# A change to a kernel

A Trainium2 kernel in Tile for eight cores. Each change is traced through the code before it is run; then its result is given, and at the end why.

## The inputs

From the reference program:

~~~python
kernel_name = 'mk_hybrid_d1_jaxref_r8_86414c'
~~~

The reference program's inputs, by name, type and shape, before any split over the cores:

~~~text
L0_attn_a_x: bfloat16 [4, 1024, 256]
L0_attn_a_q_w: bfloat16 [256, 256]
L0_attn_a_q_b: bfloat16 [256]
L0_attn_a_k_w: bfloat16 [256, 256]
L0_attn_a_k_b: bfloat16 [256]
L0_attn_a_v_w: bfloat16 [256, 256]
L0_attn_a_v_b: bfloat16 [256]
L0_attn_a_o_w: bfloat16 [256, 256]
L0_attn_a_o_b: bfloat16 [256]
L0_attn_b_Wq: bfloat16 [256, 256]
L0_attn_b_bq: bfloat16 [256]
L0_attn_b_Wk: bfloat16 [256, 256]
L0_attn_b_bk: bfloat16 [256]
L0_attn_b_Wv: bfloat16 [256, 256]
L0_attn_b_bv: bfloat16 [256]
L0_attn_b_Wo: bfloat16 [256, 256]
L0_attn_b_bo: bfloat16 [256]
L0_ffn_sw1: bfloat16 [2, 256, 176]
L0_ffn_sb1: bfloat16 [2, 176]
L0_ffn_sw2: bfloat16 [2, 176, 256]
L0_ffn_sb2: bfloat16 [2, 256]
L0_ffn_rw1: bfloat16 [32, 256, 176]
L0_ffn_rb1: bfloat16 [32, 176]
L0_ffn_rw2: bfloat16 [32, 176, 256]
L0_ffn_rb2: bfloat16 [32, 256]
L0_ffn_router_w: bfloat16 [256, 32]
L0_ffn_router_b: bfloat16 [32]
~~~

## The kernel

This version passes the check below.

~~~python
import numpy as np
import ml_dtypes
import concourse.bass as bass
import concourse.tile as tile
from concourse import mybir
BF = mybir.dt.bfloat16
F32 = mybir.dt.float32
AF = mybir.ActivationFunctionType
OP = mybir.AluOpType
AX = mybir.AxisListType
NT = 44
GROUPS = ((0,), (1,), (2,), (3,))
ORDER = tuple((L, g) for L in range(2) for g in range(len(GROUPS)))
NEG = -1.0e30
BIG = 3.0e38
def input_shard_spec():
    return {"L0_attn_a_x": (("core_a", "core_b"), None, None)}
class Slots:
    def __init__(self):
        self.t = 0
        self.work = {}
        self.ready = {}
        self.busy_m = False
        self.f_until = 0
        self.p_until = 0
        self.pool_until = 0
    def at(self, dt, ph, fn):
        self.work.setdefault(self.t + dt, {}).setdefault(ph, []).append(fn)
    def mark(self, key, dt):
        self.ready[key] = self.t + dt
    def ok(self, key):
        return self.ready.get(key, 1 << 30) <= self.t
    def drive(self, procs, until=1 << 30):
        idle = 0
        while (procs or self.work) and self.t < until:
            for p in list(procs):
                try:
                    next(p)
                except StopIteration:
                    procs.remove(p)
            cur = self.work.get(self.t, {})
            idle = 0 if cur else idle + 1
            assert idle < 100, "no progress"
            for ph in range(8):
                for fn in cur.get(ph, ()):
                    fn()
            self.work.pop(self.t, None)
            self.t += 1
def _consts():
    bf = ml_dtypes.bfloat16
    loc = np.arange(512)
    half, r = loc // 64, loc % 64
    kk = np.arange(128)
    maskb = np.where(kk[None, :] <= kk[:, None], 0.0, NEG).astype(np.float32)
    feac = np.zeros((2, 16, 4, 2, 128), np.float32)
    fear = np.zeros((2, 16, 512), np.float32)
    for c in range(2):
        own = 128 * half + 64 * c + r
        par = 128 * half + 64 * (1 - c) + r
        lim_own = half
        lim_par = half + (1 if c == 0 else 0)
        for s, (key, lim) in enumerate(((own, lim_own), (par, lim_par))):
            k4 = key.reshape(4, 128)
            feac[c, 0, :, s, :] = (k4 // 256) * 256
            feac[c, 1, :, s, :] = k4 % 256
            for i in range(1, 9):
                feac[c, 1 + i, :, s, :] = lim.reshape(4, 128) == i
        fear[c, 0] = -((own // 256) * 256)
        fear[c, 1] = -(own % 256)
        for i in range(1, 9):
            fear[c, 1 + i] = np.where(half < i, NEG, 0.0)
    fsel = np.zeros((16, 2, 2, 128), np.float32)
    for hh in range(4):
        for f in range(10):
            for L in range(2):
                if f >= 2:
                    fsel[f, L, :, 32 * hh + 19 + f] = 1.0
                elif L == 0:
                    fsel[f, L, 0, 32 * hh + 16 + f] = 1.0
                    fsel[f, L, 1, 32 * hh + 18 + f] = 1.0
    cst = np.zeros((128, 4), np.float32)
    for hh in range(4):
        cst[32 * hh + 18 : 32 * hh + 21, 0] = 1.0
        cst[32 * hh + 16 : 32 * hh + 18, 1] = 1.0
        cst[32 * hh + 20, 2] = 1.0
    ident = np.eye(128, dtype=np.float32)
    bsel = np.zeros((128, 2, 128), np.float32)
    for p in range(128):
        bsel[p, p // 64, 32 * ((p % 64) // 16) + p % 16] = 1.0
    sel = np.zeros((128, 128), np.float32)
    for p in range(128):
        sel[p // 4, p] = 1.0
    return dict(
        maskqk=maskb.astype(bf),
        maskkq=np.ascontiguousarray(maskb.T).astype(bf),
        feac=feac.reshape(2, 16, 1024).astype(bf),
        fear=fear.astype(bf),
        fsel=fsel.reshape(16, 512).astype(bf),
        cst=cst,
        ident=ident.astype(bf),
        sel=sel.astype(bf),
        bsel=bsel.reshape(128, 256).astype(bf),
    )
def kernel(tc, ins, outs):
    nc = tc.nc
    out = outs[0]
    K = _consts()
    dr = {k: nc.inline_tensor(v, name="cst_" + k) for k, v in K.items()}
    pid_sp = nc.sync.partition_id()
    c_sp = pid_sp % 2
    pid_v = nc.vector.partition_id()
    from contextlib import ExitStack
    with ExitStack() as st:
        W = st.enter_context(tc.sbuf_pool(name="w", bufs=1))
        P = st.enter_context(tc.sbuf_pool(name="p", bufs=1))
        WK = st.enter_context(tc.sbuf_pool(name="wk", bufs=2))
        HP = st.enter_context(tc.sbuf_pool(name="hp", bufs=8))
        PS = st.enter_context(tc.psum_pool(name="ps", bufs=2))
        PM = st.enter_context(tc.psum_pool(name="pm", bufs=2))
        PE2 = st.enter_context(tc.psum_pool(name="pe2", bufs=2))
        PY = st.enter_context(tc.psum_pool(name="py", bufs=1))
        PO = st.enter_context(tc.psum_pool(name="po", bufs=1))
        def ps(shape, dt=F32):
            return PS.tile(shape, dt, name="s", tag="s")
        xv = ins["L0_attn_a_x"][0].rearrange("(m h s r) d -> s h r m d", m=4, h=2, s=2, r=64)
        NG = range(len(GROUPS))
        n_of = [len(ms) for ms in GROUPS]
        xa = [P.tile([128, 4, 256], BF, name=f"xa{s}") for s in range(2)]
        xb = [[xa[s][:, GROUPS[g][0] : GROUPS[g][0] + n_of[g], :] for s in range(2)] for g in NG]
        def xload(m0, m1):
            for s in range(2):
                idx = c_sp if s == 0 else 1 - c_sp
                if m1 - m0 == 1:
                    nc.sync.dma_start(out=xa[s][:, m0, :], in_=xv[bass.ds(idx, 1), :, :, m0, :][0])
                    continue
                for h in range(2):
                    nc.sync.dma_start(
                        out=xa[s][64 * h : 64 * h + 64, m0:m1, :],
                        in_=xv[bass.ds(idx, 1), h, :, m0:m1, :][0],
                    )
        def const(name, shape, dt, dyn=False, eng=None):
            t = W.tile(shape, dt, name="k_" + name)
            src = dr[name][bass.ds(c_sp, 1), :, :][0] if dyn else dr[name][:, :]
            (eng or nc.sync).dma_start(out=t[:], in_=src)
            return t
        I = lambda n: ins["L0_" + n]
        def wload(name, eng, perm=False):
            t = W.tile([128, 2, 256], BF, name="raw_" + name)
            pat = "(p k) c -> p k c" if perm else "(k p) c -> p k c"
            eng.dma_start(out=t[:], in_=I(name)[:, :].rearrange(pat, p=128))
            return t
        def bcast_load(ap, n, name):
            t = W.tile([128, n], BF, name=name)
            nc.sync.dma_start(out=t[:], in_=ap.unsqueeze(0).broadcast_to([128, n]))
            return t
        pads = {}
        for n in ("WCa", "WRa", "WCb", "WRb"):
            pads[n] = W.tile([128, 2, 4, 4, 32], BF, name=n)
        feac = W.tile([128, 1024], BF, name="feac")
        fear = W.tile([128, 512], BF, name="fear")
        fsel = W.tile([128, 512], BF, name="fsel")
        for t in (fsel, feac, fear):
            nc.vector.memset(t[:], 0.0)
        raw = {}
        warm = W.tile([128, 4], F32, name="warm")
        xload(0, 1)
        ident = const("ident", [128, 128], BF, eng=nc.scalar)
        for n in ("attn_a_q_w", "attn_a_k_w", "attn_a_v_w"):
            raw[n] = wload(n, nc.scalar)
        cst = const("cst", [128, 4], F32)
        bsel = const("bsel", [128, 256], BF)
        bb = W.tile([128, 4, 2], BF, name="bb")
        for i, n in enumerate(("attn_a_q_b", "attn_a_k_b", "attn_b_bk", "attn_b_bq")):
            nc.sync.dma_start(out=bb[:, i, :], in_=I(n)[:].rearrange("(k p) -> p k", p=128))
        nc.sync.dma_start(out=fsel[0:16, :], in_=dr["fsel"][:, :])
        nc.sync.dma_start(out=feac[0:16, :], in_=dr["feac"][bass.ds(c_sp, 1), :, :][0])
        nc.sync.dma_start(out=fear[0:16, :], in_=dr["fear"][bass.ds(c_sp, 1), :, :][0])
        nhalf = W.tile([128, 4], F32, name="nhalf")
        nc.gpsimd.memset(nhalf[:], -0.5)
        for n in ("WCa", "WRa"):
            nc.gpsimd.memset(pads[n][:], 0.0)
        nc.vector.memset(warm[:], 0.0)
        nc.scalar.activation(warm[:], warm[:], AF.Exp)
        maskqk = const("maskqk", [128, 128], BF)
        xload(1, 4)
        biasp = W.tile([128, 4, 4], F32, name="biasp")
        def mkbias():
            bp = ps([128, 2, 4, 2])
            for gg in range(2):
                nc.tensor.matmul(
                    bp[:, gg], bsel[:, 128 * gg : 128 * gg + 128], bb[:].rearrange("p i k -> p (i k)"),
                    start=(gg == 0), stop=True, skip_group_check=True,
                )
            bo = biasp[:].rearrange("p i (k gg) -> p gg i k", gg=2)
            for i, (sc, col) in enumerate(((0.25, 0), (1.0, 1), (0.25, 2), (1.0, 3))):
                nc.vector.tensor_scalar(
                    out=bo[:, :, i], in0=bp[:, :, i], scalar1=sc, scalar2=cst[:, col : col + 1], op0=OP.mult, op1=OP.add
                )
        maskkq = const("maskkq", [128, 128], BF)
        raw["attn_a_o_w"] = wload("attn_a_o_w", nc.sync)
        rw = W.tile([128, 2, 32], BF, name="rw")
        nc.sync.dma_start(out=rw[:], in_=I("ffn_router_w")[:, :].rearrange("(p k) c -> p k c", p=128))
        sel = const("sel", [128, 128], BF)
        vbc = W.tile([128, 2, 2], BF, name="vbc")
        for i, n in enumerate(("attn_a_v_b", "attn_b_bv")):
            nc.sync.dma_start(out=vbc[:, i, :], in_=I(n)[:].rearrange("(k p) -> p k", p=128))
        obb = [bcast_load(I("attn_a_o_b")[:], 256, "oba"), bcast_load(I("attn_b_bo")[:], 256, "obb")]
        W1 = W.tile([128, 2, 32, 176], BF, name="W1")
        W1f = W1[:].rearrange("p k e h -> p k (e h)")
        def W1R(t):
            return 128, lambda k: W1f[:, k, t : t + 44 * 127 + 1 : 44]
        W1s = W.tile([128, 2, 2, 176], BF, name="W1s")
        W2 = W.tile([128, NT, 256], BF, name="W2")
        W2s = W.tile([128, 3, 256], BF, name="W2s")
        B2 = W.tile([34, 256], BF, name="B2")
        nc.sync.dma_start(out=W1s[:], in_=I("ffn_sw1")[:, :, :].rearrange("e (p k) h -> p e k h", p=128))
        nc.sync.dma_start(out=W2s[:, 0:2, :], in_=I("ffn_sw2")[:, 0:128, :].rearrange("e p d -> p e d"))
        for e in range(2):
            nc.sync.dma_start(out=W2s[48 * e : 48 * e + 48, 2, :], in_=I("ffn_sw2")[e, 128:176, :])
        w0s = W.tile([128, 2, 176], BF, name="w0s")
        w0r = W.tile([128, 32], BF, name="w0r")
        w0 = W.tile([128, 32, 176], BF, name="w0")
        nc.sync.dma_start(out=w0s[:], in_=I("ffn_sw1")[:, 0, :].unsqueeze(0).broadcast_to([128, 2, 176]))
        nc.sync.dma_start(out=w0r[:], in_=I("ffn_router_w")[0, :].unsqueeze(0).broadcast_to([128, 32]))
        nc.sync.dma_start(out=B2[0:32, :], in_=I("ffn_rb2")[:, :])
        nc.sync.dma_start(out=B2[32:34, :], in_=I("ffn_sb2")[:, :])
        W1r = W.tile([128, 32, 2, 176], BF, name="W1r")
        for q in range(4):
            nc.sync.dma_start(
                out=W1r[:, 8 * q : 8 * q + 8, :, :].rearrange("p e k h -> p e (k h)"),
                in_=I("ffn_rw1")[8 * q : 8 * q + 8, :, :].rearrange("e (p k) h -> p e (k h)", p=128),
            )
            nc.sync.dma_start(
                out=w0[:, 8 * q : 8 * q + 8, :],
                in_=I("ffn_rw1")[8 * q : 8 * q + 8, 0, :].unsqueeze(0).broadcast_to([128, 8, 176]),
            )
        w2v = I("ffn_rw2")[:, :, :].rearrange("e h d -> (e h) d").rearrange("(p t) d -> p t d", t=NT)
        def load2():
            for tq in range(4):
                nc.sync.dma_start(out=W2[:, 11 * tq : 11 * tq + 11, :], in_=w2v[:, 11 * tq : 11 * tq + 11, :])
            for n in ("attn_b_Wq", "attn_b_Wk", "attn_b_Wv"):
                raw[n] = wload(n, nc.sync, perm=True)
            raw["attn_b_Wo"] = wload("attn_b_Wo", nc.sync)
        def transpose_w(n, perm=True):
            tps = ps([128, 2, 256], BF)
            for k in range(2):
                for o in range(2):
                    src = raw[n][:, o, k::2] if perm else raw[n][:, o, 128 * k : 128 * k + 128]
                    nc.tensor.transpose(tps[:, k, 128 * o : 128 * o + 128], src, ident[:])
            return tps
        def padded(src, scale, name, eng):
            t = pads[name]
            if name[2] == "b":
                nc.gpsimd.memset(t[:], 0.0)
            if eng is nc.scalar:
                for k in range(2):
                    nc.scalar.activation(
                        t[:, k, :, :, 0:16].rearrange("p g h d -> p (g h) d"),
                        src[:, k, :].rearrange("p (c d) -> p c d", d=16), AF.Copy, scale=scale,
                    )
                return t
            for k in range(2):
                (eng or nc.vector).tensor_scalar(
                    out=t[:, k, :, :, 0:16].rearrange("p g h d -> p (g h) d"),
                    in0=src[:, k, :].rearrange("p (c d) -> p c d", d=16),
                    scalar1=scale, scalar2=None, op0=OP.mult,
                )
            return t
        def plain(src, name):
            t = W.tile([128, 2, 256], BF, name=name)
            nc.scalar.copy(t[:], src[:])
            return t
        WC, WR, WV, WO = [None, None], [None, None], [None, None], [None, None]
        eps = 1e-5
        S = Slots()
        def ln_a(tiles):
            n = len(tiles)
            mv = WK.tile([128, n, 2], F32, name=f"mv{n}", bufs=3)
            for i, t in enumerate(tiles):
                bs = WK.tile([128, 6], F32, name="bs")
                nc.vector.bn_stats(out=bs[:], in_=t)
                nc.vector.bn_aggr(out=mv[:, i, :], in_=bs[:])
            rs = WK.tile([128, n], F32, name=f"rs{n}", bufs=3)
            nc.gpsimd.tensor_scalar(out=rs[:], in0=mv[:, :, 1], scalar1=eps, scalar2=0.0, op0=OP.add, op1=OP.add)
            nc.gpsimd.tensor_tensor(out=rs[:], in0=rs[:], in1=nhalf[:, 0:n], op=OP.pow)
            return mv, rs
        def ln_b(tiles, mvrs, one=False):
            mv, rs = mvrs
            xns = []
            for i, t in enumerate(tiles):
                xn = WK.tile([128, 256], BF, name="xn", bufs=6)
                nc.vector.tensor_scalar(
                    out=xn[:], in0=t, scalar1=mv[:, i, 0:1], scalar2=rs[:, i : i + 1],
                    op0=OP.subtract, op1=OP.mult,
                )
                if one:
                    nc.vector.memset(xn[:, 0:1], 1.0)
                xns.append(xn)
            return xns
        def ln_stats(tiles, one=False):
            return ln_b(tiles, ln_a(tiles), one)
        def fill(cnt):
            if S.f_until >= S.t + 5:
                return
            t = ps([128, 512])
            for _ in range(cnt):
                nc.tensor.matmul(t[:], ident[:], feac[:, 0:512], start=True, stop=True, skip_group_check=True)
        def ln_turn(xns, dst, copy=None):
            for i, xn in enumerate(xns):
                tp = ps([128, 2, 128], BF)
                for k in range(2):
                    nc.tensor.transpose(tp[:, k, :], xn[:, k::2], ident[:])
                (copy or nc.vector.tensor_copy)(dst[:, :, 128 * i : 128 * i + 128], tp[:])
        def ln_slots(tiles, dst, d, one=False):
            box = []
            S.at(0, 5, lambda: box.extend(ln_stats(tiles, one)))
            S.at(d, 5, lambda: ln_turn(box, dst))
        RT = [P.tile([128, 4, 4, 128], BF, name=f"RT{L}") for L in range(2)]
        CT = [P.tile([128, 4, 4, 2, 128], BF, name=f"CT{L}") for L in range(2)]
        V = [P.tile([128, 4, 2, 16, 17], BF, name=f"V{L}") for L in range(2)]
        NM = [P.tile([128, 4, 32], BF, name=f"NM{i}") for i in range(4)]
        nmi = [0]
        def proj_qd(L, g, qd, xO, xP):
            m0, n = GROUPS[g][0], n_of[g]
            crp = ps([128, 384])
            cpf = crp[:, 0:256]
            cp = cpf.rearrange("p (m s k) -> p m s k", m=n, s=2)
            rp = crp[:, 256:384]
            for k in range(2):
                for s, xs in enumerate((xO, xP)):
                    nc.tensor.matmul(
                        cp[:, :, s, :], WC[L][:, k, qd, :, :].rearrange("p h d -> p (h d)"), xs[:, k, :],
                        start=(k == 0 and s == 0), stop=(k == 1), skip_group_check=True,
                    )
            nc.tensor.matmul(
                cpf, fsel[:, 256 * L : 256 * L + 128], feac[:, 256 * m0 : 256 * (m0 + n)],
                start=False, stop=True, skip_group_check=True,
            )
            for k in range(2):
                nc.tensor.matmul(
                    rp, WR[L][:, k, qd, :, :].rearrange("p h d -> p (h d)"), xO[:, k, :],
                    start=False, stop=False, skip_group_check=True,
                )
            nc.tensor.matmul(
                rp, fsel[:, 256 * L + 128 : 256 * L + 256], fear[:, 128 * m0 : 128 * (m0 + n)], start=False, stop=True,
                skip_group_check=True,
            )
            nc.scalar.activation(
                CT[L][:, qd, m0 : m0 + n].rearrange("p m s k -> p (m s k)"), cpf,
                AF.Identity, bias=biasp[:, 2 * L, qd : qd + 1],
            )
            nc.scalar.activation(
                RT[L][:, qd, m0 : m0 + n, :].rearrange("p m q -> p (m q)"), rp,
                AF.Identity, bias=biasp[:, 2 * L + 1, qd : qd + 1],
            )
        def proj_v(L, g, i, xO, xP):
            m = GROUPS[g][i]
            vp = ps([128, 2, 256])
            for s, xs in enumerate((xO, xP)):
                for k in range(2):
                    nc.tensor.matmul(
                        vp[:, s, :], xs[:, k, 128 * i : 128 * i + 128], WV[L][:, k, :],
                        start=(s == 0 and k == 0), stop=(k == 1), skip_group_check=True,
                    )
            nc.scalar.copy(
                V[L][:, m, :, :, 0:16].rearrange("p s h d -> p (s h) d"),
                vp[:].rearrange("p s (h d) -> p (s h) d", d=16),
            )
        def project(L, g, xO, xP):
            for qd in range(4):
                S.at(0, 5, lambda qd=qd: proj_qd(L, g, qd, xO, xP))
                S.mark(("proj", L, g, qd), 1)
                S.p_until = S.t + 2
                yield
                if qd == 0:
                    for i in range(n_of[g]):
                        S.at(0, 5, lambda i=i: proj_v(L, g, i, xO, xP))
                        S.mark(("v", L, g), 1)
                        yield
        RM = {}
        mcount, ecount = [0], [0]
        def mbank():
            mcount[0] += 1
            if S.t >= S.f_until and mcount[0] % 3 == 0:
                return PY.tile([128, 512], F32, name="y", tag="y")
            return PM.tile([128, 512], F32, name="m", tag="m")
        def ebank():
            ecount[0] += 1
            if S.t >= S.f_until and S.t >= S.p_until and ecount[0] % 3 == 0:
                return ps([128, 512])
            return PE2.tile([128, 512], F32, name="e", tag="e")
        def max_pair(L, g, qd, m, ch, pair, box):
            nch = 1 if m < 2 else 2
            ncols = min(256 * (m + 1) - 512 * ch, 512)
            hs = (2 * pair, 2 * pair + 1)
            tiles = {}
            def mms():
                for hh in hs:
                    tiles[hh] = mbank()
                    nc.tensor.matmul(
                        tiles[hh][:, 0:ncols],
                        RT[L][32 * hh : 32 * hh + 32, qd, m, :],
                        CT[L][32 * hh : 32 * hh + 32, qd, 2 * ch : 2 * ch + ncols // 256].rearrange("p m s k -> p (m s k)"),
                        start=True, stop=True, skip_group_check=True,
                    )
            def red():
                if "mx" not in box:
                    box["mx"] = WK.tile([128, 4, nch], F32, name=f"mx{nch}", bufs=4)
                for hh in hs:
                    if ch == nch - 1:
                        nc.tensor.matmul(
                            tiles[hh][:, ncols - 256 : ncols - 128], ident[:], maskqk[:],
                            start=False, stop=True, skip_group_check=True,
                        )
                for hh in hs:
                    nc.vector.tensor_reduce(
                        out=box["mx"][:, hh, ch : ch + 1], in_=tiles[hh][:, 0:ncols], axis=AX.X, op=OP.max
                    )
            S.at(0, 0, mms)
            S.at(0, 1, red)
        def max_done(L, g, qd, i, box):
            m = GROUPS[g][i]
            def neg():
                nm = NM[nmi[0] % 4]
                nmi[0] += 1
                box["nm"] = nm
                mx = box["mx"]
                if m < 2:
                    nc.vector.tensor_scalar(
                        out=nm[:, :, 20], in0=mx[:, :, 0], scalar1=-1.0, scalar2=None, op0=OP.mult
                    )
                else:
                    nc.vector.tensor_reduce(out=nm[:, :, 20], in_=mx[:], axis=AX.X, op=OP.max, negate=True)
            def turn():
                if i == 0:
                    RM[L, g, qd] = WK.tile([128, 256], BF, name="rm", bufs=4)
                tp = ps([128, 128], BF)
                nc.tensor.transpose(tp[:], box["nm"][:].rearrange("p h d -> p (h d)"), ident[:])
                nc.vector.tensor_tensor(
                    out=RM[L, g, qd][:, 128 * i : 128 * i + 128], in0=RT[L][:, qd, m, :], in1=tp[:], op=OP.add
                )
            S.at(0, 1, neg)
            S.at(1, 5, turn)
        def proc_max():
            for L, g in ORDER:
                for qd in range(4):
                    while not S.ok(("proj", L, g, qd)):
                        S.busy_m = False
                        yield
                    S.busy_m = True
                    for i, m in enumerate(GROUPS[g]):
                        box = {}
                        nch = 1 if m < 2 else 2
                        for ch in range(nch):
                            for j in range(2):
                                max_pair(L, g, qd, m, ch, S.t % 2, box)
                                if ch == nch - 1 and j == 1:
                                    max_done(L, g, qd, i, box)
                                    if i == n_of[g] - 1:
                                        S.mark(("rm", L, g, qd), 2)
                                yield
            S.busy_m = False
        def exp_units(g):
            ms = GROUPS[g]
            units, cur, used = [], [], 0
            for km in range(ms[-1] + 1):
                i0 = next(i for i, m in enumerate(ms) if m >= km)
                nq = 128 * (len(ms) - i0)
                if used + 2 * nq > 512:
                    units.append(cur)
                    cur, used = [], 0
                cur.append((km, i0, nq, used))
                used += 2 * nq
            units.append(cur)
            return units
        def exp_pair(L, g, qd, unit, pair, ob):
            ms = GROUPS[g]
            hs = (2 * pair, 2 * pair + 1)
            total = unit[-1][3] + 2 * unit[-1][2]
            tiles, pts = {}, {}
            def mms():
                for hh in hs:
                    tiles[hh] = ebank()
                st = True
                for km, i0, nq, c0 in unit:
                    for s in range(2):
                        for hh in hs:
                            nc.tensor.matmul(
                                tiles[hh][:, c0 + s * nq : c0 + (s + 1) * nq],
                                CT[L][32 * hh : 32 * hh + 32, qd, km, s, :],
                                RM[L, g, qd][32 * hh : 32 * hh + 32, 128 * i0 : 128 * i0 + nq],
                                start=st, stop=True, skip_group_check=True,
                            )
                        st = False
            def ex():
                for km, i0, nq, c0 in unit:
                    if km in ms:
                        for hh in hs:
                            nc.tensor.matmul(
                                tiles[hh][:, c0 : c0 + 128], ident[:], maskkq[:], start=False, stop=True,
                                skip_group_check=True,
                            )
                for hh in hs:
                    pts[hh] = WK.tile([128, 512], BF, name=f"P{hh}", tag=f"P{hh}", bufs=3)
                    nc.scalar.activation(pts[hh][:, 0:total], tiles[hh][:, 0:total], AF.Exp)
            def pv():
                if not ob:
                    ob.append(PO.tile([128, 512], F32, name="o", tag="o"))
                    ob.append(True)
                for hh in hs:
                    h = 4 * qd + hh
                    for km, i0, nq, c0 in unit:
                        for i in range(i0, len(ms)):
                            for s in range(2):
                                c = c0 + s * nq + 128 * (i - i0)
                                nc.tensor.matmul(
                                    ob[0][:, 68 * i + 17 * hh : 68 * i + 17 * hh + 17], pts[hh][:, c : c + 128], V[L][:, km, s, h, :],
                                    start=ob[1], stop=True, skip_group_check=True,
                                )
                                ob[1] = False
            S.at(0, 0, mms)
            S.at(0, 1, ex)
            S.at(1, 3, pv)
        def norm(qd, ob, on, n):
            oq = ob[0][:, 0 : 68 * n].rearrange("p (i h d) -> p i h d", i=n, h=4)
            rec = WK.tile([128, n, 4, 1], F32, name=f"rec{n}")
            nc.vector.reciprocal(rec[:], oq[:, :, :, 16:17])
            nc.vector.tensor_tensor(
                out=on[:, :, 4 * qd : 4 * qd + 4, :], in0=oq[:, :, :, 0:16],
                in1=rec[:].broadcast_to([128, n, 4, 16]), op=OP.mult,
            )
        def out_turn(on, oTs, n):
            for i in range(n):
                tp = ps([128, 2, 128], BF)
                for k in range(2):
                    nc.tensor.transpose(
                        tp[:, k, :], on[:, i, 8 * k : 8 * k + 8, :].rearrange("p h d -> p (h d)"), ident[:]
                    )
                oT = WK.tile([128, 2, 128], BF, name="oT", bufs=4)
                nc.scalar.copy(oT[:], tp[:])
                oTs.append(oT)
        def out_proj(L, g, oTs):
            for i in range(n_of[g]):
                yp = ps([128, 256])
                for k in range(2):
                    nc.tensor.matmul(yp[:], oTs[i][:, k, :], WO[L][:, k, :], start=(k == 0), stop=(k == 1))
                nc.vector.tensor_tensor(out=X[g][:, i, :], in0=X[g][:, i, :], in1=yp[:], op=OP.add)
        def proc_exp():
            for L, g in ORDER:
                n = n_of[g]
                on = WK.tile([128, n, 16, 16], BF, name=f"on{n}")
                units = exp_units(g)
                for qd in range(4):
                    while not (S.ok(("rm", L, g, qd)) and S.ok(("v", L, g))):
                        yield
                    ob = []
                    for u in units:
                        for j in range(2):
                            exp_pair(L, g, qd, u, 1 - S.t % 2, ob)
                            if u is units[-1] and j == 1:
                                S.at(1, 3, lambda qd=qd, ob=ob, on=on, n=n: norm(qd, ob, on, n))
                                if qd == 3:
                                    oTs = []
                                    S.at(2, 1, lambda on=on, oTs=oTs, n=n: out_turn(on, oTs, n))
                                    S.at(2, 5, lambda L=L, g=g, oTs=oTs: out_proj(L, g, oTs))
                                    S.mark(("x", L, g), 2)
                            yield
        G = [P.tile([128, n_of[g], 34], BF, name=f"G{g}") for g in NG]
        def router(g, xT):
            n = n_of[g]
            lp = ps([128, n, 32])
            for i in range(n):
                for k in range(2):
                    nc.tensor.matmul(
                        lp[:, i, :], xT[:, k, 128 * i : 128 * i + 128], rw[:, k, :],
                        start=(i == 0 and k == 0), stop=(k == 1), skip_group_check=True,
                    )
            lg = WK.tile([128, n, 32], F32, name=f"lg{n}")
            nc.vector.tensor_copy(lg[:], lp[:])
            m8 = WK.tile([128, n, 8], F32, name=f"m8{n}")
            nmx = WK.tile([128, n], F32, name=f"nmx{n}")
            ex = WK.tile([128, n, 32], F32, name=f"ex{n}")
            sm = WK.tile([128, n], F32, name=f"sm{n}")
            for i in range(n):
                nc.vector.max(out=m8[:, i, :], in_=lg[:, i, :])
            nc.vector.tensor_scalar(out=nmx[:], in0=m8[:, :, 0], scalar1=-1.0, scalar2=None, op0=OP.mult)
            for i in range(n):
                nc.scalar.activation(ex[:, i, :], lg[:, i, :], AF.Exp, bias=nmx[:, i : i + 1])
                nc.vector.scalar_tensor_tensor(
                    out=ex[:, i, :], in0=lg[:, i, :], scalar=m8[:, i, 5:6], in1=ex[:, i, :],
                    op0=OP.is_ge, op1=OP.mult, accum_out=sm[:, i : i + 1],
                )
            nc.vector.reciprocal(sm[:], sm[:])
            for i in range(n):
                nc.vector.tensor_scalar(
                    out=G[g][:, i, 0:32], in0=ex[:, i, :], scalar1=sm[:, i : i + 1], scalar2=None, op0=OP.mult
                )
        GT, GB = {}, {}
        def gates(L, g):
            n = n_of[g]
            gp = ps([34, 128 * n], BF)
            for i in range(n):
                nc.tensor.transpose(gp[:, 128 * i : 128 * i + 128], G[g][:, i, :], ident[:])
            GT[L, g] = WK.tile([34, 128 * n], BF, name=f"gT{n}")
            nc.vector.tensor_copy(GT[L, g][:], gp[:])
        def gates2(L, g):
            n = n_of[g]
            gbp = ps([128, 128 * n])
            nc.tensor.matmul(gbp[:], sel[0:34, :], GT[L, g][:], start=True, stop=True)
            GB[L, g] = WK.tile([128, 128 * n], BF, name=f"gb{n}")
            nc.vector.tensor_copy(GB[L, g][:], gbp[:])
        def w1s(t):
            if t < 2:
                return 128, lambda k: W1s[:, t, k, 0:128]
            return 96, lambda k: W1x[:, k, :]
        def w2s(t):
            return (W2s[:, t, :], 128) if t < 2 else (W2s[0:96, 2, :], 96)
        def ffn(L, g, xT, xres, dst):
            fb = {}
            n = n_of[g]
            nq = 128 * n
            per = 4 // n
            jobs = [(lo, min(lo + per, 3), True) for lo in range(0, 3, per)]
            jobs += [(lo, lo + per, False) for lo in range(0, NT, per)]
            def yacc(i, lhsT, rhs):
                if "y" not in fb:
                    fb["y"] = PY.tile([128, n, 256], F32, name="y", tag="y")
                    fb["st"] = True
                nc.tensor.matmul(fb["y"][:, i, :], lhsT, rhs, start=fb["st"], stop=True, skip_group_check=True)
                fb["st"] = False
            def first(lo, hi, shared, hsb):
                hp = ps([128, per, nq])
                hs = HP.tile([128, per, nq], BF, name="hs", tag="hs")
                hsb.append(hs)
                w1f = w1s if shared else W1R
                for i, t in enumerate(range(lo, hi)):
                    kk, aps = w1f(t)
                    for k in range(2):
                        nc.tensor.matmul(
                            hp[0:kk, i, :], aps(k), xT[:, k, :],
                            start=(i == 0 and k == 0), stop=(k == 1), skip_group_check=True,
                        )
                if not shared:
                    nc.scalar.activation(hs[:], hp[:], AF.Relu)
                else:
                    full = min(hi, 2) - lo
                    if full > 0:
                        nc.scalar.activation(hs[:, 0:full, :], hp[:, 0:full, :], AF.Relu, scale=0.5)
                    if hi == 3:
                        nc.scalar.activation(hs[0:96, 2 - lo, :], hp[0:96, 2 - lo, :], AF.Relu, scale=0.5)
            def gate(hsb, eng):
                eng.tensor_tensor(
                    out=hsb[0][:], in0=hsb[0][:],
                    in1=GB[L, g][:].unsqueeze(1).broadcast_to([128, per, nq]), op=OP.mult,
                )
            def second(lo, hi, shared, hsb):
                for i, t in enumerate(range(lo, hi)):
                    w2, kk = w2s(t) if shared else (W2[:, t, :], 128)
                    for q in range(n):
                        yacc(q, hsb[0][0:kk, i, 128 * q : 128 * q + 128], w2)
            def bias2():
                for q in range(n):
                    yacc(q, GT[L, g][:, 128 * q : 128 * q + 128], B2[:, :])
            gslot = S.ready["gb", L, g]
            for j, (lo, hi, shared) in enumerate(jobs):
                hsb = []
                S.f_until = S.t + 5
                a = (lo, hi, shared, hsb)
                S.at(0, 2, lambda a=a: first(*a))
                if not shared:
                    eng = nc.vector if S.t < S.pool_until or (not S.busy_m and j % 3) else nc.gpsimd
                    S.at(max(0, gslot - S.t), 2, lambda hsb=hsb, eng=eng: gate(hsb, eng))
                    S.at(max(3, gslot + 2 - S.t), 4, lambda a=a: second(*a))
                else:
                    S.at(2, 4, lambda a=a: second(*a))
                if j == 4:
                    S.at(max(1, gslot - S.t), 4, bias2)
                if j == len(jobs) - 1:
                    def fin():
                        for q in range(n):
                            nc.vector.tensor_tensor(
                                out=dst[:, q, :], in0=xres[:, q, :], in1=fb["y"][:, q, :], op=OP.add
                            )
                    S.at(3, 4, fin)
                yield
        base = [None, None]
        def mkbase(L):
            if L == 0:
                WO[0] = plain(transpose_w("attn_a_o_w", perm=False), "WOa")
            else:
                WV[1], WO[1] = raw["attn_b_Wv"], raw["attn_b_Wo"]
            bp = ps([128, 256])
            for k in range(2):
                nc.tensor.matmul(
                    bp[:], vbc[:, L, k : k + 1].broadcast_to([128, 128]), WO[L][:, k, :], start=(k == 0), stop=(k == 1)
                )
            b_ = W.tile([128, 256], F32, name=f"base{L}")
            nc.vector.tensor_tensor(out=b_[:], in0=bp[:], in1=obb[L][:], op=OP.add)
            base[L] = b_
        X = [P.tile([128, n_of[g], 256], F32, name=f"X{g}") for g in NG]
        xO = [P.tile([128, 2, 128 * n_of[g]], BF, name=f"xO{g}") for g in NG]
        xP = [P.tile([128, 2, 128 * n_of[g]], BF, name=f"xP{g}") for g in NG]
        xF = [P.tile([128, 2, 128 * n_of[g]], BF, name=f"xF{g}") for g in NG]
        W1x = W.tile([128, 2, 96], BF, name="W1x")
        def late():
            for k in range(2):
                nc.gpsimd.tensor_tensor(out=rw[:, k, :], in0=rw[:, k, :], in1=w0r[:], op=OP.subtract)
                nc.gpsimd.tensor_tensor(out=W1s[:, :, k, :], in0=W1s[:, :, k, :], in1=w0s[:], op=OP.subtract)
            for e in range(2):
                nc.gpsimd.tensor_copy(W1x[:, :, 48 * e : 48 * e + 48], W1s[:, e, :, 128:176])
                nc.sync.dma_start(out=W1x[0:1, 0, 48 * e : 48 * e + 48], in_=I("ffn_sb1")[e, 128:176].unsqueeze(0))
            nc.sync.dma_start(out=rw[0:1, 0, :], in_=I("ffn_router_b")[:].unsqueeze(0))
            nc.sync.dma_start(out=W1s[0:1, :, 0, :], in_=I("ffn_sb1")[:, :].unsqueeze(0))
        def fold(q, k, eng):
            eng.tensor_tensor(
                out=W1[:, k, 4 * q : 4 * q + 4, :], in0=W1r[:, 4 * q : 4 * q + 4, k, :],
                in1=w0[:, 4 * q : 4 * q + 4, :], op=OP.subtract,
            )
            if k == 0:
                nc.sync.dma_start(
                    out=W1[0:1, 0, 4 * q : 4 * q + 4, :], in_=I("ffn_rb1")[4 * q : 4 * q + 4, :].unsqueeze(0)
                )
        def addbase(L, g):
            for mm in range(n_of[g]):
                nc.gpsimd.tensor_tensor(
                    out=X[g][:, mm, :], in0=(xb[g][0] if L == 0 else X[g])[:, mm, :], in1=base[L][:], op=OP.add
                )
        def exchange(g):
            with tc.collective(replica_groups=[list(range(8))], shared_outs=[ev[g][:]], sems=1) as cc:
                (recv,) = cc.sems
                cc.remote_dma_broadcast_einops(
                    ev[g][:], xO[g][:].rearrange("p k c -> p (k c)"), remote_sem=recv, repeat="R p f -> S p R f"
                )
                cc.wait_inc(recv, 16, acquire=[ev[g][:]])
            evq = ev[g][:].rearrange("p (b s) f -> p b s f", s=2)
            nc.vector.tensor_copy(
                xP[g][:].rearrange("p k c -> p (k c)"),
                evq[:, bass.ds(pid_v // 2, 1), bass.ds(1 - pid_v % 2, 1), :].rearrange("p a b f -> p (a b f)"),
            )
        ov = out[:, :, :].rearrange("b (m h c r) d -> b c h r m d", m=4, h=2, c=2, r=64)
        def output(g, yo):
            with tc.collective(replica_groups=[list(range(8))], shared_outs=[ev[g][:]], sems=1) as cc:
                (recv,) = cc.sems
                cc.remote_dma_broadcast_einops(
                    ev[g][:], yo[:].rearrange("p m c -> p (m c)"), remote_sem=recv, repeat="R p f -> S p R f"
                )
                cc.wait_inc(recv, 16, acquire=[ev[g][:]])
            for h in range(2):
                for c in range(2):
                    for i, m in enumerate(GROUPS[g]):
                        (nc.sync if c == 0 else nc.scalar).dma_start(
                            out=ov[:, c, h, :, m, :].rearrange("b r d -> r b d"),
                            in_=ev[g][64 * h : 64 * h + 64, c::2, 256 * i : 256 * i + 256],
                        )
        ev = [P.tile([128, 8, 256 * n_of[g]], BF, name=f"ev{g}") for g in NG]
        yo = [P.tile([128, n_of[g], 256], BF, name=f"yo{g}") for g in NG]
        def setup0():
            WC[0] = padded(transpose_w("attn_a_q_w"), 0.25, "WCa", None)
            WR[0] = padded(transpose_w("attn_a_k_w"), 1.0, "WRa", nc.scalar)
        def setup1():
            WV[0] = plain(transpose_w("attn_a_v_w"), "WVa")
        def padb():
            WC[1] = padded(raw["attn_b_Wk"], 0.25, "WCb", nc.gpsimd)
            WR[1] = padded(raw["attn_b_Wq"], 1.0, "WRb", nc.gpsimd)
        def xtiles(g):
            return [X[g][:, i, :] for i in range(n_of[g])]
        LNB = {}
        def proc_proj():
            def src(g, s):
                return [xb[g][s][:, i, :] for i in range(n_of[g])]
            def pre(g, stage):
                for s in range(2):
                    if stage == 0:
                        LNB[g, s] = ln_a(src(g, s))
                    elif stage == 1:
                        LNB[g, s] = ln_b(src(g, s), LNB[g, s])
                    else:
                        ln_turn(LNB[g, s], (xO, xP)[s][g], nc.scalar.copy if g == 0 and s else None)
            def begin():
                pre(0, 0)
                nc.gpsimd.memset(V[0][:, :, :, :, 16:17], 1.0)
                for t in NM:
                    nc.gpsimd.memset(t[:], 0.0)
                for t in G:
                    nc.gpsimd.memset(t[:, :, 32:34], 0.5)
                nc.gpsimd.memset(V[1][:, :, :, :, 16:17], 1.0)
                pre(0, 1)
                setup0()
                pre(0, 2)
                mkbias()
                setup1()
            S.at(0, 5, begin)
            for g in NG[1:]:
                for stage in range(3):
                    S.at((0, 2, 4, 6)[g] + stage, 5, lambda g=g, stage=stage: pre(g, stage))
            yield
            S.at(6, 5, lambda: mkbase(0))
            S.at(7, 6, lambda: [addbase(0, i) for i in NG])
            S.at(8, 6, late)
            pq = [(q, 0) for q in range(8)] + [(q, 1) for q in range(2)]
            for i, (q, k) in enumerate(pq):
                S.at(4 + i, 7, lambda q=q, k=k: fold(q, k, nc.gpsimd))
            for q in range(2, 8):
                S.at(8 + q, 7, lambda q=q: fold(q, 1, nc.vector))
            S.at(9, 7, load2)
            S.at(17, 7, padb)
            for g in NG:
                yield from project(0, g, xO[g], xP[g])
            S.at(0, 5, lambda: mkbase(1))
            yield
            for g in NG:
                while not S.ok(("xo", g)):
                    yield
                yield from project(1, g, xO[g], xP[g])
        def proc_ln():
            for L, g in ORDER:
                while not S.ok(("x", L, g)):
                    yield
                box = []
                S.at(0, 6, lambda g=g, box=box: box.append(ln_a(xtiles(g))))
                S.at(1, 1, lambda g=g, box=box: box.append(ln_b(xtiles(g), box[0], True)))
                S.at(1, 5, lambda L=L, g=g, box=box: (fill(6 if L + g else 2), ln_turn(box[1], xF[g])))
                S.at(2, 0, lambda: fill(2))
                S.at(2, 1, lambda g=g: router(g, xF[g]))
                S.at(3, 5, lambda L=L, g=g: gates(L, g))
                S.at(4, 1, lambda L=L, g=g: gates2(L, g))
                S.mark(("xf", L, g), 2)
                S.mark(("gb", L, g), 4)
        def proc_ffn():
            for L, g in ORDER:
                while not S.ok(("xf", L, g)):
                    yield
                yield from ffn(L, g, xF[g], X[g], X[g] if L == 0 else yo[g])
                if L == 0:
                    box = []
                    S.at(3, 5, lambda g=g, box=box: box.append(ln_a(xtiles(g))))
                    S.at(4, 1, lambda g=g, box=box: box.append(ln_b(xtiles(g), box[0])))
                    S.at(4, 5, lambda g=g, box=box: ln_turn(box[1], xO[g]))
                    S.at(4, 6, lambda g=g: exchange(g))
                    S.at(6, 6, lambda g=g: addbase(1, g))
                    S.mark(("xo", g), 9)
                    S.pool_until = S.t + 8
                else:
                    S.at(2, 6, lambda g=g: output(g, yo[g]))
        procs = [proc_max(), proc_exp(), proc_ln(), proc_ffn(), proc_proj()]
        with tc.manual_schedule(engines={mybir.EngineType.PE, mybir.EngineType.DVE, mybir.EngineType.Pool}):
            S.drive(procs, until=18)
        with tc.manual_schedule(engines={mybir.EngineType.PE}):
            S.drive(procs)
~~~

## The check

Each version is built for the chip and then run in the instruction-level simulator with its race detector on. The run must end, and the outputs must be finite and agree with the reference within bounds. A version can fail by a data race, a semaphore race, a deadlock, NaN or inf, wrong values, a read of memory that it has not written, or a refusal by the build. The simulator fills memory that was never written with NaN and refuses most reads of bytes that still belong to an earlier tile. Tile gives a tile its slot at its first write; tiles of one tag take their slots in the order in which the code first writes them, while other ready work may be reordered; a deadlock over slots is found when the kernel is built.

## Change 1, to the kernel above

~~~diff
--- before.py
+++ after.py
@@ -41,7 +41,7 @@
             cur = self.work.get(self.t, {})
             idle = 0 if cur else idle + 1
             assert idle < 100, "no progress"
-            for ph in range(8):
+            for ph in (0, 1, 2, 3, 4, 4.5, 5, 6, 7):
                 for fn in cur.get(ph, ()):
                     fn()
             self.work.pop(self.t, None)
@@ -299,8 +299,8 @@
             return xns
         def ln_stats(tiles, one=False):
             return ln_b(tiles, ln_a(tiles), one)
-        def fill(cnt):
-            if S.f_until >= S.t + 5:
+        def fill(cnt, force=False):
+            if S.f_until >= S.t + 5 and not force:
                 return
             t = ps([128, 512])
             for _ in range(cnt):
@@ -473,7 +473,7 @@
                 used += 2 * nq
             units.append(cur)
             return units
-        def exp_pair(L, g, qd, unit, pair, ob):
+        def exp_pair(L, g, qd, unit, pair, ob, last):
             ms = GROUPS[g]
             hs = (2 * pair, 2 * pair + 1)
             total = unit[-1][3] + 2 * unit[-1][2]
@@ -520,7 +520,7 @@
                                 ob[1] = False
             S.at(0, 0, mms)
             S.at(0, 1, ex)
-            S.at(1, 3, pv)
+            S.at(*((0, 4.5) if last else (1, 3)), pv)
         def norm(qd, ob, on, n):
             oq = ob[0][:, 0 : 68 * n].rearrange("p (i h d) -> p i h d", i=n, h=4)
             rec = WK.tile([128, n, 4, 1], F32, name=f"rec{n}")
@@ -556,14 +556,16 @@
                     ob = []
                     for u in units:
                         for j in range(2):
-                            exp_pair(L, g, qd, u, 1 - S.t % 2, ob)
-                            if u is units[-1] and j == 1:
-                                S.at(1, 3, lambda qd=qd, ob=ob, on=on, n=n: norm(qd, ob, on, n))
-                                if qd == 3:
-                                    oTs = []
-                                    S.at(2, 1, lambda on=on, oTs=oTs, n=n: out_turn(on, oTs, n))
-                                    S.at(2, 5, lambda L=L, g=g, oTs=oTs: out_proj(L, g, oTs))
-                                    S.mark(("x", L, g), 2)
+                            end = u is units[-1] and j == 1
+                            last = end and qd == 3
+                            exp_pair(L, g, qd, u, 1 - S.t % 2, ob, last)
+                            if end:
+                                S.at(*((0, 4.5) if last else (1, 3)), lambda qd=qd, ob=ob, on=on, n=n: norm(qd, ob, on, n))
+                            if last:
+                                oTs = []
+                                S.at(1, 1, lambda on=on, oTs=oTs, n=n: out_turn(on, oTs, n))
+                                S.at(1, 5, lambda L=L, g=g, oTs=oTs: out_proj(L, g, oTs))
+                                S.mark(("x", L, g), 1)
                             yield
         G = [P.tile([128, n_of[g], 34], BF, name=f"G{g}") for g in NG]
         def router(g, xT):
@@ -673,6 +675,8 @@
                     S.at(max(3, gslot + 2 - S.t), 4, lambda a=a: second(*a))
                 else:
                     S.at(2, 4, lambda a=a: second(*a))
+                if L + g == 0 and j < 4:
+                    S.at(0, 3, lambda: fill(1, True))
                 if j == 4:
                     S.at(max(1, gslot - S.t), 4, bias2)
                 if j == len(jobs) - 1:
@@ -801,7 +805,7 @@
             for i, (q, k) in enumerate(pq):
                 S.at(4 + i, 7, lambda q=q, k=k: fold(q, k, nc.gpsimd))
             for q in range(2, 8):
-                S.at(8 + q, 7, lambda q=q: fold(q, 1, nc.vector))
+                S.at(6 + q, 7, lambda q=q: fold(q, 1, nc.vector))
             S.at(9, 7, load2)
             S.at(17, 7, padb)
             for g in NG:
~~~

### Trace

1. Hunks in order.
- `drive`: the phase list gains 4.5, between 4 and 5.
- `fill`: gains `force`, which skips the `f_until` guard. It takes a PSUM `ps` tile (tag `s`, 2 slots).
- `exp_pair`: gains `last`. `pv` goes to (0, 4.5) instead of (1, 3); it touches the PO bank `o` and the tiles `P{hh}`.
- `proc_exp`: the last `norm` goes to (0, 4.5), `out_turn` from (2,1) to (1,1), `out_proj` from (2,5) to (1,5), and mark `x` from 2 to 1.
- `ffn`: for L=0, g=0, j<4, a forced `fill(1)` at phase 3.
- `proc_proj`: the vector folds go from `8 + q` to `6 + q`; they write `W1[:, 1, ...]`.

2. `drive`: are 4.5 entries ever missed? `cur` is fetched after all generators have advanced, so an `S.at(0, 4.5, …)` added this slot is in `cur` when the phase loop runs. `cur.get(ph, ())` takes 4.5 as a key. No entry is dropped.

3. First trips of the timeline. `begin` is in slot 0. `project(0,0)` issues qd 0 in slot 1, V in slot 2, and qd 1 to 3 in slots 3 to 5. `proc_max` takes slots 2-3, 4-5, 6-7 and 8-9; `rm` becomes ready at 5, 7, 9 and 11. `proc_exp` takes slots 5-6, 7-8, 9-10 and 11-12. So (0,0) ends in slot X=12.

4. Is the order inside slot 12 right? The j=0 pair of qd 3 ran in slot 11, so its `pv` is at slot 12 phase 3. It creates the PO tile and issues `start=ob[1]` as True once. The j=1 pair runs `mms` at phase 0, `ex` at phase 1 (which fills `pts`) and `pv` at 4.5. `norm` is appended after that `pv` in the same list. All four heads are therefore accumulated before `reciprocal`. The pair is `1 - S.t % 2` and the two slots are consecutive, so both pairs are covered. For g=2 and g=3 there are two units; only the final pair has `last`, and the earlier pairs land at phase 3 of that slot at the latest.

5. PO has one slot. Does qd 2 still hold it when qd 3 begins? The qd 2 `norm` is at (1,3) of slot 10, that is slot 11 phase 3; the qd 3 tile is first written in slot 12 phase 3. The next group's first `pv` comes at least in slot 14, after the slot 12 `norm`. The single bank is released in program order.

6. `on` is written by `norm` at slot 12 phase 4.5 and read by `out_turn` at slot 13 phase 1. `oTs` is filled there and read by `out_proj` at slot 13 phase 5. The mark `x` makes `proc_ln` start in slot 13, where `ln_a` is at phase 6, after `out_proj`. Is `X[0]` initialised, and does `WO[0]` exist? `mkbase(0)` was registered at t=1, so it runs in slot 7, and `addbase` in slot 8. Both precede slot 13.

7. Downstream for (0,0): `ln_b` and `ln_turn` in slot 14, `router` in slot 15 phase 1, `gates` in slot 16 phase 5, `gates2` in slot 17 phase 1. `xf` is ready at 15 and `gb` at 17. `late` ran in slot 9 phase 6, so `rw`, `W1s` and `W1x` are rewritten before slot 15.

8. Is `W1` complete when FFN first reads it? With `per = 4` the shared job is j=0 in slot 15; the first routed job is in slot 16 phase 2. `W1R` strides over every expert, so every fold is needed. The Pool folds were registered at t=1 in slots 5 to 14. The vector folds are `1 + 6 + q`, q=2..7, in slots 9 to 14, phase 7. All are issued before slot 16 phase 2. With the old offset q=7 would have fallen in slot 16 phase 7, too late in program order; the moved offset closes that. The folds write disjoint q and k ranges and read `W1r` and `w0`, loaded by DMAs issued much earlier that wait on no Vector fold.

9. Gate timing: `gslot` = 17. The slot 16 job gates at `max(0, 17-16)`, slot 17 phase 2, after `gates2` at phase 1; its `second` is in slot 19. The slot 17 job gates in slot 17 as well, after its own `first`, which was appended just before it. `bias2` (j=4) is in slot 20, and `GT` is from slot 16. `W2` loads were issued in slot 10. The accumulator `y` opens in slot 17 phase 4.

10. These gates now fall inside the first `manual_schedule` region, which ends at slot 18. Does Pool or Vector order cycle there? `GB` comes from Vector at phase 1 and the gate follows at phase 2; `padb` is in slot 18. Program order itself is an acyclic order for all three fixed engines.

11. Tag `s` with two slots: can a new tile need a slot whose reader comes later? The only `ps` tile held across functions is from `ebank`, taken in phase 0 and read by `ex` in phase 1. A fixed PE order would lock if a further `ps` tile were first written between while both slots were held by tiles whose last use comes later in that order, since `ex` can add a mask matmul. Functions inserted earlier come first in phase 1: `out_turn` (one tile), `router` (one), `gates2` (one). `ebank` takes `ps` only when `S.t >= S.f_until`. `router` is at X+3, the slot where FFN starts or is already running, and `f_until` is set by the generator before the phases run, to at least X+8; `gates2` is at X+5. So whenever one of those two runs, `ebank` stays with PE2. `out_turn` alone at X+1 takes the other slot only. No third tile arises.

12. Forced `fill` in slots 15 to 18 at phase 3: are any `ps` tiles live there? `first` at phase 2 issues its Relu read before phase 3, and the `ebank` tile was read at phase 1. `fill` writes [128,512] fp32, which is 2048 bytes, one bank, from `ident` and `feac`; the latter was memset in full and then loaded. Nobody reads the result, just as with the unforced fills. bf16 operands and a 512-column output fit one bank by the Trainium skill's PSUM page.

13. Do the `y` bank and `mbank` collide after the shift? `mbank` uses PY only at `S.t >= f_until`, that is five slots after the last job; `fin` is three slots after it. At an FFN start, `f_until` moves before phase 0, and the first `yacc` is two slots later. All these are relative offsets and stay intact.

14. Work buffers: `P{hh}` (3 slots) are consumed earlier than before for the last pair. `oT` lives from phase 1 to 5 of one slot. `mv1` overlaps at most twice against three buffers. `xn` stays within its six.

15. Weighing. No fault was found. The riskiest new access is the first routed `first` reading `W1` in slot 16, closed by `S.at(6 + q, 7, …)` ending in slot 14. Next is the slot 12 `norm`, closed by list order at 4.5. Arithmetic is unchanged. The forecast is that the version passes; the remaining doubt is slot scheduling in the free engines after slot 18.

Verdict before the run: it passes the check (chance of passing: 88 in 100).

### Result

The version passed the check.

## Why change 1 passed

A near version read memory that it had not written, or went out of bounds:

~~~text
concourse.bass_interp.WorkerFailure: Worker process crashed during simulation: 1 (exit code 1), 2 (exit code 1), 3 (exit code 1), 4 (exit code 1), 5 (exit code 1), 6 (exit code 1), 7 (exit code 1), 8 (exit code 1)
Worker 1 raised RuntimeError: Attempt to read data for sbuf tensor W1_188 (id: 33) accessed memory that's partially uninitialized
(The other workers' errors are in this exception's `raised`, and on stderr.)
~~~

From that version to this one:

~~~diff
--- before.py
+++ after.py
@@ -806,5 +806,5 @@
                 S.at(4 + i, 7, lambda q=q, k=k: fold(q, k, nc.gpsimd))
             for q in range(2, 8):
-                S.at(8 + q, 7, lambda q=q: fold(q, 1, nc.vector))
+                S.at(6 + q, 7, lambda q=q: fold(q, 1, nc.vector))
             S.at(9, 7, load2)
             S.at(17, 7, padb)
~~~

`W1R` takes 128 columns at a step of 44, so each routed tile crosses all 32 experts, and `first` reads both k halves. Every fold must therefore be written before the first routed matmul.

This change marks `x` one slot earlier. Group 0 of layer 0 ends its attention in slot 12, `x` is ready in 13 and `xf` in 15. The shared job takes slot 15, and the first routed `first` runs in slot 16, phase 2.

The Vector folds are registered in slot 1. With `S.at(6 + q, 7, ...)` the last one, q=7, is written in slot 14, phase 7, before that read. With `8 + q` it falls in slot 16, phase 7, after it.

The near version differs in that line alone. Its message, "tensor W1_188 ... partially uninitialized", fits the unwritten k=1 part of experts 28 to 31; that exact part is likely, as the message names only the tensor. In the kernel before the change `x` came a slot later, so the first routed read was in slot 17 and `8 + q` was still in time.

The deciding rule comes from the code and the message: a read written ahead of its writer has nothing to wait for.

On a chip. No chip run of this version is shown, and a pass in the simulator leaves that open.

The trace in hindsight. The forecast was right. Step 8 decided it: "vector folds are `1 + 6 + q`, q=2..7, in slots 9 to 14" recounts correctly. So does its remark that the old offset puts q=7 in slot 16, phase 7, which is what the near version's run shows.

Steps 3, 7 and 9 recount to the same slots: `rm` at 5, 7, 9 and 11, the last pair in 12, `xf` at 15, `gb` at 17.



Step 10 on order cycles and step 14 on buffer counts were argued briefly. The pass settles both, together with the doubt left about scheduling after slot 18.

To carry over. When a change to a slot-driven schedule brings a consumer forward, recount the slot and phase of the last producer of every byte it reads, above all when a strided read crosses a whole tensor that is filled piece by piece.
